# A change to a kernel

A Trainium2 kernel in raw Bass. Each change is traced through the code before it is run; then its result is given, and at the end why.

## The inputs

From the reference program:

~~~python
kernel_name = 'mk_macaron_d1_jaxref_r8_33ab12'
_drawn_inputs = setup_inputs
def setup_inputs(seed: int=0):
    np.random.seed(seed)
    _w = jnp.asarray
    def _L0_attn_setup():
        import jax, jax.numpy as jnp
        import numpy as np
        B, N, D = (4, 512, 128)
        EPS = 1e-05
        key = jax.random.key(seed)
        kx, kq, kk, kv, ka, kg, ko = jax.random.split(key, 7)
        s = D ** (-0.5)
        return {'x': jax.random.normal(kx, (B, N, D), dtype=jnp.float32), 'gamma': jnp.ones((D,), dtype=jnp.float32), 'wq': jax.random.normal(kq, (D, D), dtype=jnp.float32) * s, 'wk': jax.random.normal(kk, (D, D), dtype=jnp.float32) * s, 'wv': jax.random.normal(kv, (D, D), dtype=jnp.float32) * s, 'wa': jax.random.normal(ka, (D, 2 * D), dtype=jnp.float32) * s, 'wg': jax.random.normal(kg, (D, D), dtype=jnp.float32) * s, 'wo': jax.random.normal(ko, (D, D), dtype=jnp.float32) * s}
    _L0_attn_in = _L0_attn_setup()
    def _L0_ffn_setup():
        import jax, jax.numpy as jnp
        import numpy as np
        BLOCK = 16
        _GRID = jnp.array([0.0, 0.5, 1.0, 1.5, 2.0, 3.0, 4.0, 6.0], dtype=jnp.float32)
        _MID = jnp.array([0.25, 0.75, 1.25, 1.75, 2.5, 3.5, 5.0], dtype=jnp.float32)
        def fp4_quant_dequant(x):
            shape = x.shape
            xb = x.reshape(shape[:-1] + (shape[-1] // BLOCK, BLOCK))
            scale = jnp.max(jnp.abs(xb), axis=-1, keepdims=True) / 6.0
            scale = jnp.maximum(scale, jnp.float32(1e-12))
            xn = xb / scale
            idx = jnp.searchsorted(_MID, jnp.abs(xn))
            q = _GRID[idx] * jnp.sign(xn) * scale
            return q.reshape(shape)
        def fp4_linear(x, w):
            xq = fp4_quant_dequant(x)
            wq = fp4_quant_dequant(w)
            return jnp.einsum('bsk,nk->bsn', xq, wq)
        key = jax.random.key(seed)
        k1, k2, k3, k4 = jax.random.split(key, 4)
        H, I = (128, 352)
        x = jax.random.normal(k1, (4, 512, H), dtype=jnp.float32)
        w_gate = jax.random.normal(k2, (I, H), dtype=jnp.float32) * 0.02
        w_up = jax.random.normal(k3, (I, H), dtype=jnp.float32) * 0.02
        w_down = jax.random.normal(k4, (H, I), dtype=jnp.float32) * 0.02
        return {'x': x, 'w_gate': w_gate, 'w_up': w_up, 'w_down': w_down}
    _L0_ffn_in = _L0_ffn_setup()
    _d = {'L0_attn_x': _L0_attn_in['x'], 'L0_attn_gamma': _L0_attn_in['gamma'], 'L0_attn_wq': _L0_attn_in['wq'], 'L0_attn_wk': _L0_attn_in['wk'], 'L0_attn_wv': _L0_attn_in['wv'], 'L0_attn_wa': _L0_attn_in['wa'], 'L0_attn_wg': _L0_attn_in['wg'], 'L0_attn_wo': _L0_attn_in['wo'], 'L0_ffn_w_gate': _L0_ffn_in['w_gate'], 'L0_ffn_w_up': _L0_ffn_in['w_up'], 'L0_ffn_w_down': _L0_ffn_in['w_down']}
    _x0 = _d['L0_attn_x']
    _d['L0_attn_x'] = jax.random.normal(jax.random.fold_in(jax.random.key(seed), 1), (8, 256, 128), dtype=_x0.dtype)
    del _x0
    return _d
def setup_inputs(seed=0):
    import zlib
    import numpy as np
    out = dict(_drawn_inputs(seed))
    spreads = {'L0_attn_gamma': (1.0, 0.2)}
    factors = {'L0_ffn_w_gate': 4.936, 'L0_ffn_w_up': 4.626, 'L0_ffn_w_down': 4.722}
    for name, (base, spread) in spreads.items():
        noise = np.random.default_rng([zlib.crc32(name.encode()), seed]).standard_normal(out[name].shape)
        drawn = base * np.exp(spread * noise) if base else spread * noise
        out[name] = jnp.asarray(drawn.astype(out[name].dtype))
    for name, factor in factors.items():
        out[name] = (out[name] * factor).astype(out[name].dtype)
    return out
~~~

## The kernel

This version passes the check below. Parts that the changes do not touch are left out, as marked.

~~~python
from contextlib import ExitStack
import concourse.bass as bass
import numpy as np
from concourse import mybir
ALU = mybir.AluOpType
ACT = mybir.ActivationFunctionType
AX = mybir.AxisListType
F32 = mybir.dt.float32
BF16 = mybir.dt.bfloat16
P = 128
BANK = 512
BLOCK = 16
EPS = 1e-5
SIXTH = float(np.float32(1.0 / 6.0))
SCALE_MIN = 1e-12
TIE_DOWN = 1.0 + 2.0 ** -22
SQUARE_SCALE = float(2.0 ** 11 / np.sqrt(6.0))
MAGIC = float(2 ** 15 * round(4.0 / 3.0 * 2 ** 22 / 2 ** 15))
TO_INTEGER = float(1.5 * 2 ** 23)
TINY = 1e-18
def wait(eng, sem, value):
    if isinstance(value, int) and value <= 0:
        return
    eng.wait_ge(sem, value)
def macaron(nc, x, gamma, wq, wk, wv, wa, wg, wo, w_gate, w_up, w_down, out):
    B, N, D = x.shape
    I = w_gate.shape[0]
    assert D == P and N == 2 * P
    TILES = B * N // P
    PAIRS = TILES // 2
    XB = 2 * D // BLOCK
    HB = 2 * I // BLOCK
    PD = 2 * D
    PI = 2 * I
    CH = [(c, min(P, I - c)) for c in range(0, I, P)]
    NCH = len(CH)
    GU_COLS = 2 * NCH * D
    W_COLS = GU_COLS + I
    REST = CH[-1][1]
    LOADS = 4
    TL = TILES // LOADS
    CHUNK = BANK
    CHUNKS = B * N // CHUNK
    SEQS = CHUNK // N
    CHUNK_TILES = CHUNK // P
    x_v = x.rearrange("b (s p) d -> p (b s) d", p=P)
    out_v = out.rearrange("b (s p) d -> p (b s) d", p=P)
    with ExitStack() as ctx:
        def sb(name, shape, dt=F32):
            return ctx.enter_context(nc.sbuf_tensor(name, shape, dt))
        def sem(name):
            return ctx.enter_context(nc.semaphore(name))
        psum = ctx.enter_context(nc.psum_tensor("psum", [P, 8, BANK], F32))
        x_tok = sb("x_tok", [P, TILES, D])
# ... lines 55 to 64 left out
        w_sq = sb("w_sq", [P, W_COLS], BF16)
        w_round = sb("w_round", [P, W_COLS])
# ... lines 67 to 77 left out
        mean = sb("mean", [P, TILES])
        mean_var = sb("mean_var", [P, TILES, 2])
        norm_sq = sb("norm_sq", [P, TILES])
        norm_scale = sb("norm_scale", [P, TILES])
        x_norm = sb("x_norm", [P, 2, PD])
        x_amax = sb("x_amax", [P, 2, XB])
        x_nscale = sb("x_nscale", [P, 2, XB])
        x_inv = sb("x_inv", [P, 2, XB])
        x_val = sb("x_val", [P, 2, PD])
        x_sq = sb("x_sq", [P, 2, PD], BF16)
        x_round = sb("x_round", [P, 2, PD])
        x_fp4 = sb("x_fp4", [P, 2, PD])
        x_T = sb("x_T", [P, 2, PD])
        silu = sb("silu", [P, 2, 2, I])
        hid = sb("hid", [P, 2, PI])
        h_amax = sb("h_amax", [P, 2, HB])
        h_nscale = sb("h_nscale", [P, 2, HB])
        h_inv = sb("h_inv", [P, 2, HB])
        h_val = sb("h_val", [P, 2, PI])
        h_sq = sb("h_sq", [P, 2, PI], BF16)
        h_round = sb("h_round", [P, 2, PI])
        h_fp4 = sb("h_fp4", [P, 2, PI])
        h_T = sb("h_T", [P, 2, 2, NCH, P])
        L = B * N
# ... lines 102 to 120 left out
        GATE, UP, XT, HT, DOWN = 0, 2, 4, 5, 7
        A_RI, A_QK, A_VG, A_XT = 0, 2, 5, 4
        A_OUT = 0
# ... lines 124 to 141 left out
        w_amaxed = sem("w_amaxed")
        w_scaled = sem("w_scaled")
        w_inverse = sem("w_inverse")
        w_valued = sem("w_valued")
        w_squared = sem("w_squared")
        w_added = sem("w_added")
        w_rounded = sem("w_rounded")
# ... lines 149 to 154 left out
        pair_stated = [sem(f"pair_stated{t}") for t in range(2)]
        pair_varied = [sem(f"pair_varied{t}") for t in range(2)]
        norm_squared = sem("norm_squared")
        norm_ready = sem("norm_ready")
        x_normed = sem("x_normed")
        x_amaxed = sem("x_amaxed")
        x_scaled = sem("x_scaled")
        x_inverse = sem("x_inverse")
        x_valued = sem("x_valued")
        x_squared = sem("x_squared")
        x_added = sem("x_added")
        x_rounded = sem("x_rounded")
        x_fp4ed = sem("x_fp4ed")
        x_turned = sem("x_turned")
# ... lines 169 to 172 left out
        h_amaxed = sem("h_amaxed")
        h_scaled = sem("h_scaled")
        h_inverse = sem("h_inverse")
        h_valued = sem("h_valued")
        h_squared = sem("h_squared")
        h_added = sem("h_added")
        h_rounded = sem("h_rounded")
        h_fp4ed = sem("h_fp4ed")
        h_turned = sem("h_turned")
        h_T_ready = sem("h_T_ready")
        down_ready = sem("down_ready")
# ... lines 184 to 222 left out
        attn_added = sem("attn_added")
        def wait_apart(eng, sem, value):
            eng.wait_ge(consts, 1)
            eng.wait_ge(sem, value)
        def blocks(ap, n):
            return ap.rearrange("p (b k) -> p b k", k=BLOCK)
        def spread(ap, n):
            return ap.unsqueeze(2).to_broadcast([P, n, BLOCK])
        block = ctx.enter_context(nc.Block())
        @block.sync
        def _(sp):
            for n in range(LOADS):
                sp.dma_start(x_tok[:, n * TL:(n + 1) * TL, :], x_v[:, n * TL:(n + 1) * TL, :]).then_inc(x_in[n], 16)
            sp.dma_start(gamma_col[:, :], gamma.rearrange("(p o) -> p o", o=1)).then_inc(gamma_in, 16)
            for n, w in enumerate((wq, wk, wv, wg)):
                sp.dma_start(proj_raw[:, 2 + n, :], w).then_inc(proj_in, 16)
            sp.dma_start(proj_raw[:, 0:2, :], wa.rearrange("k (c n) -> k c n", c=2)).then_inc(proj_in, 16)
            sp.dma_start(wo_sb[:, :], wo).then_inc(proj_in, 16)
            with sp.Fori(0, PAIRS) as i:
                sp.wait_ge(ffn_added, PAIRS + 3 + i)
                sp.dma_start(out_v[:, bass.ds(2 * i, 2), :], x_tok[:, bass.ds(2 * i, 2), :]).then_inc(out_done, 16)
            sp.wait_ge(out_done, 16 * PAIRS)
        @block.tensor
        def _(pe):
            def turn_x(i, slot):
                pe.wait_ge(x_fp4ed, i + 1)
                wait(pe, x_T_ready, i)
                for t in range(2):
                    mm = nc.tensor.transpose(psum[:, XT, t * P:(t + 1) * P],
                                             x_fp4[:, slot, t * D:(t + 1) * D], ident[:, :])
                mm.then_inc(x_turned, 1)
            def gate_up_mm(i, slot):
                pe.wait_ge(x_T_ready, i + 1)
                wait(pe, hid_ready, i)
                for t in range(2):
                    nc.tensor.matmul(psum[:, GATE + t, 0:I], x_T[:, slot, t * P:(t + 1) * P], gate_T[:, :],
                                     start=True, stop=True)
                    mm = nc.tensor.matmul(psum[:, UP + t, 0:I], x_T[:, slot, t * P:(t + 1) * P], up_T[:, :],
                                          start=True, stop=True)
                mm.then_inc(gate_up, 1)
            def turn_h(i, slot):
                pe.wait_ge(h_fp4ed, i + 1)
                pe.wait_ge(h_T_ready, i + 1)
                for t in range(2):
                    for c, (at, n) in enumerate(CH):
                        mm = nc.tensor.transpose(psum[0:n, HT + t, c * P:(c + 1) * P],
                                                 h_fp4[:, slot, t * I + at:t * I + at + n], ident[:, :])
                mm.then_inc(h_turned, 1)
            def down_mm(i, slot):
                pe.wait_ge(h_T_ready, i + 2)
                pe.wait_ge(ffn_added, i + 2)
                for t in range(2):
                    for c, (at, n) in enumerate(CH):
                        mm = nc.tensor.matmul(psum[:, DOWN, t * D:(t + 1) * D],
                                              h_T[0:n, slot, t, c, :], down_T[0:n, c, :],
                                              start=(c == 0), stop=(c == NCH - 1))
                mm.then_inc(down_ready, 1)
            def ffn(first):
                def step(i, slot):
                    turn_h(i - 1, 1 - slot)
                    turn_x(i + 1, 1 - slot)
                    gate_up_mm(i + 1, 1 - slot)
                    down_mm(i - 1, 1 - slot)
                turn_x(first, 0)
                if first == 0:
                    pe.wait_ge(w_ready, 2)
                gate_up_mm(first, 0)
                turn_x(first + 1, 1)
                if first == 0:
                    turn_down_weights()
                gate_up_mm(first + 1, 1)
                if first == 0:
                    pe.wait_ge(w_ready, 4)
                    pe.wait_ge(ht_pad, 1)
                step(first + 1, 1)
                with pe.Fori((first + 2) // 2, (first + PAIRS - 2) // 2) as j:
                    for s in range(2):
                        step(2 * j + s, s)
                step(first + PAIRS - 2, 0)
                for s in range(2):
                    turn_h(first + PAIRS - 2 + s, s)
                    down_mm(first + PAIRS - 2 + s, s)
            def turn_down_weights():
                pe.wait_ge(w_fp4ed, 2)
                for c, (at, n) in enumerate(CH):
                    mm = nc.tensor.transpose(psum[0:n, DOWN, c * P:(c + 1) * P],
                                             w_raw[:, GU_COLS + at:GU_COLS + at + n], ident[:, :])
                mm.then_inc(w_turned, 1)
# ... lines 311 to 318 left out
            def turn_a(i, slot):
                pe.wait_ge(a_normed, 2 * i + 2)
                wait(pe, a_T_ready, i)
                for t in range(2):
                    mm = nc.tensor.transpose(psum[:, A_XT, t * P:(t + 1) * P],
                                             a_norm[:, slot, t * D:(t + 1) * D], ident[:, :])
                mm.then_inc(a_turned, 1)
# ... lines 326 to 363 left out
        def _(act):
            def square_weights(n, a, b):
                act.wait_ge(w_valued, n)
                nc.scalar.activation(w_sq[:, a:b], w_raw[:, a:b], ACT.Square, scale=SQUARE_SCALE).then_inc(w_squared, 1)
            def down_weights():
                square_weights(2, GU_COLS, W_COLS)
                act.wait_ge(w_turned, 3)
                nc.scalar.copy(down_T[:, 0:NCH - 1, :], psum[:, DOWN, 0:(NCH - 1) * P].rearrange("p (c n) -> p c n", n=D)
                               ).then_inc(w_ready, 1)
                nc.scalar.copy(down_T[0:REST, NCH - 1, :], psum[0:REST, DOWN, (NCH - 1) * P:NCH * P]).then_inc(w_ready, 1)
            def square_x(i, slot):
                act.wait_ge(x_valued, i + 1)
                nc.scalar.activation(x_sq[:, slot, :], x_val[:, slot, :], ACT.Square,
                                     scale=SQUARE_SCALE).then_inc(x_squared, 1)
            def copy_x(i, slot):
                act.wait_ge(x_turned, i + 1)
                wait(act, gate_up, i - 1)
                nc.scalar.copy(x_T[:, slot, :], xT_ps).then_inc(x_T_ready, 1)
            def silu_gate(i, slot):
                act.wait_ge(gate_up, i + 1)
                nc.scalar.activation(silu[:, slot, :, :], gate_ps, ACT.Silu).then_inc(silu_ready, 1)
            def square_h(i, slot):
                act.wait_ge(h_valued, i + 1)
                nc.scalar.activation(h_sq[:, slot, :], h_val[:, slot, :], ACT.Square,
                                     scale=SQUARE_SCALE).then_inc(h_squared, 1)
            def copy_h(i, slot):
                act.wait_ge(h_turned, i + 3)
                act.wait_ge(down_ready, i + 1)
                nc.scalar.copy(h_T[:, slot, :, :, :].rearrange("p t c k -> p t (c k)"), hT_ps).then_inc(h_T_ready, 1)
            def ffn(first):
                def step(i, slot):
                    copy_h(i - 1, 1 - slot)
                    copy_x(i + 1, 1 - slot)
                    square_h(i, slot)
                    square_x(i + 2, slot)
                    silu_gate(i + 1, 1 - slot)
                square_x(first, 0)
                copy_x(first, 0)
                square_x(first + 1, 1)
                copy_x(first + 1, 1)
                silu_gate(first, 0)
                if first == 0:
                    down_weights()
                square_h(first, 0)
                square_x(first + 2, 0)
                silu_gate(first + 1, 1)
                step(first + 1, 1)
                with act.Fori((first + 2) // 2, (first + PAIRS - 2) // 2) as j:
                    for s in range(2):
                        step(2 * j + s, s)
                last = first + PAIRS - 2
                copy_h(last - 1, 1)
                copy_x(last + 1, 1)
                square_h(last, 0)
                silu_gate(last + 1, 1)
                copy_h(last, 0)
                square_h(last + 1, 1)
                copy_h(last + 1, 1)
            act.dma_start(w_raw[:, 0:(NCH - 1) * D].rearrange("p (c k) -> p c k", k=D),
                          w_gate[0:(NCH - 1) * P, :].rearrange("(c p) k -> p c k", p=P)).then_inc(w_in, 16)
            act.dma_start(w_raw[0:REST, (NCH - 1) * D:NCH * D], w_gate[(NCH - 1) * P:I, :]).then_inc(w_in, 16)
# ... lines 425 to 436 left out
            def copy_a(i, slot):
                act.wait_ge(a_turned, i + 1)
                wait(act, projected, i - 1)
                nc.scalar.copy(a_T[:, slot, :], psum[:, A_XT, 0:PD]).then_inc(a_T_ready, 1)
            def take(i, slot):
                act.wait_ge(projected, i + 1)
                wait(act, kv_ready, i - 1)
                wait(act, q_gate_ready, i - 1)
                wait(act, radius2_ready, i - 1)
                nc.scalar.copy(qk[:, slot, :, :].rearrange("p h n -> p (h n)"), psum[:, A_QK + slot, :]).then_inc(qk_copied, 1)
                nc.scalar.activation(a_sq[:, slot, :, :].rearrange("p h n -> p (h n)"), psum[:, A_RI + slot, :],
                                     ACT.Square).then_inc(a_squared, 1)
                nc.scalar.activation(gate[:, slot, :], psum[:, A_VG + slot, N:2 * N], ACT.Silu).then_inc(gate_ready, 1)
# ... lines 450 to 479 left out
            for c in range(CHUNKS):
# ... lines 481 to 485 left out
                nc.scalar.activation(cosine[:, at], cosine[:, at], ACT.Sin, scale=float(-2 * np.pi),
                                     bias=half_pi[:, 0:1]).then_inc(cos_ready, 1)
            ffn(PAIRS)
        @block.gpsimd
        def _(pool):
            def layer_norm_scale(first, n, done, count):
                at = slice(first, first + n)
                pool.wait_ge(varied, done)
                nc.gpsimd.tensor_scalar(norm_sq[:, at], mean_var[:, at, 1], EPS, None, ALU.add).then_inc(norm_squared, 1)
                nc.gpsimd.tensor_copy(mean[:, at], mean_var[:, at, 0]).then_inc(norm_ready, 1)
                pool.wait_ge(norm_squared, count)
                nc.gpsimd.tensor_tensor(norm_scale[:, at], norm_sq[:, at], minus_half[:, 0:n], ALU.pow).then_inc(norm_ready, 1)
            def value_x(i, slot):
                pool.wait_ge(x_inverse, i + 1)
                nc.gpsimd.tensor_tensor(blocks(x_val[:, slot, :], XB), blocks(x_norm[:, slot, :], XB),
                                        spread(x_inv[:, slot, :], XB), ALU.mult).then_inc(x_valued, 1)
            def value_h(i, slot):
                pool.wait_ge(h_inverse, i + 1)
                nc.gpsimd.tensor_tensor(blocks(h_val[:, slot, :], HB), blocks(hid[:, slot, :], HB),
                                        spread(h_inv[:, slot, :], HB), ALU.mult).then_inc(h_valued, 1)
            def fp4_h(i, slot):
                pool.wait_ge(h_rounded, i + 1)
                pool.wait_ge(h_turned, i + 1)
                nc.gpsimd.tensor_tensor(blocks(h_fp4[:, slot, :], HB), blocks(h_round[:, slot, :], HB),
                                        spread(h_nscale[:, slot, :], HB), ALU.mult).then_inc(h_fp4ed, 1)
            def attn_norm_scale(i, slot, varied):
                at = bass.ds(2 * i, 2)
                wait_apart(pool, pair_varied[0], varied)
                wait_apart(pool, pair_varied[1], varied)
                nc.gpsimd.tensor_scalar(pair_sq[:, slot, :], pair_mean_var[:, slot, :, 1], D + EPS, EPS * EPS,
                                        ALU.mult, ALU.add).then_inc(norm_squared, 1)
                nc.gpsimd.tensor_copy(mean[:, at], pair_mean_var[:, slot, :, 0]).then_inc(norm_ready, 1)
                pool.wait_ge(norm_squared, i + 2)
                nc.gpsimd.tensor_tensor(norm_scale[:, at], pair_sq[:, slot, :], minus_half[:, 0:2], ALU.pow
                                        ).then_inc(norm_ready, 1)
            def ffn(first):
                value_x(first, 0)
                value_x(first + 1, 1)
                for s in range(2):
                    value_h(first + s, s)
                    value_x(first + s + 2, s)
                    fp4_h(first + s, s)
                with pool.Fori((first + 2) // 2, (first + PAIRS - 2) // 2) as j:
                    i = 2 * j
                    for s in range(2):
                        value_h(i + s, s)
                        value_x(i + s + 2, s)
                        if first == 0:
                            attn_norm_scale(i + s - 2, s, i + s + 1)
                        fp4_h(i + s, s)
                for s in range(2):
                    value_h(first + PAIRS - 2 + s, s)
                    if first == 0:
                        attn_norm_scale(PAIRS - 4 + s, s, PAIRS - 1 + s)
                    fp4_h(first + PAIRS - 2 + s, s)
                if first == 0:
                    for s in range(2):
                        attn_norm_scale(PAIRS - 2 + s, s, PAIRS + 1 + s)
            nc.gpsimd.memset(warm[:, :], 0.0).then_inc(warm_zero, 1)
            nc.gpsimd.memset(ident[:, :], 0.0).then_inc(ident_zero, 1)
            nc.gpsimd.memset(minus_half[:, :], -0.5).then_inc(consts, 1)
            nc.gpsimd.memset(half_pi[:, :], float(np.pi / 2)).then_inc(consts, 1)
            nc.gpsimd.memset(tiny[:, :], TINY).then_inc(consts, 1)
            nc.gpsimd.memset(zeros[:, :], 0.0).then_inc(consts, 1)
            pool.wait_ge(ident_zero, 1)
            nc.gpsimd.affine_select(out=ident[:, :], in_=ident[:, :], compare_op=ALU.not_equal, fill=1.0,
                                    base=0, pattern=[[-1, P]], channel_multiplier=1).then_inc(ident_ready, 1)
            pool.wait_ge(consts, 1)
            layer_norm_scale(0, TILES, TILES, 1)
            pool.wait_ge(gamma_in, 16)
# ... lines 556 to 581 left out
            def turn_kv(c):
                at = bass.ds(c * CHUNK, CHUNK)
                pool.wait_ge(sin_ready, c + 1)
                nc.gpsimd.tensor_tensor(y_half[:, at], kv[:, at], sine[:, at], ALU.mult).then_inc(kv_turned, 1)
                pool.wait_ge(cos_ready, c + 1)
                nc.gpsimd.tensor_tensor(denom[:, at], kv[:, at], cosine[:, at], ALU.mult).then_inc(kv_turned, 1)
            def sine_back(c):
                at = bass.ds(c * CHUNK, CHUNK)
                pool.wait_ge(scanned, 2 * c + 1)
                nc.gpsimd.tensor_tensor(y_half[:, at], sine[:, at], tangent[:, at], ALU.mult).then_inc(sin_back, 1)
# ... lines 592 to 600 left out
        def _(dve):
# ... lines 602 to 611 left out
            nc.vector.memset(w_raw[REST:P, (2 * NCH - 1) * D:2 * NCH * D], 0.0).then_inc(w_pad, 1)
            def tile_stats(t, t_slot, out, done):
                nc.vector.bn_stats(stats[:, t_slot, :], x_tok[:, bass.ds(t, 1), :].rearrange("p a b -> p (a b)")
                                   ).then_inc(stated, 1)
                dve.wait_ge(stated, done)
                nc.vector.bn_aggr(out, stats[:, t_slot, :]).then_inc(varied, 1)
            def normed(out, t):
                at = bass.ds(t, 1)
                return nc.vector.tensor_scalar(out, x_tok[:, at, :].rearrange("p a b -> p (a b)"),
                                               mean[:, at], norm_scale[:, at], ALU.subtract, ALU.mult)
            def scales(amax, nscale, inv, amaxed, scaled, inverse, done):
                dve.wait_ge(amaxed, done)
                nc.vector.tensor_scalar(nscale, amax, -SIXTH, -SCALE_MIN, ALU.mult, ALU.min).then_inc(scaled, 1)
                nc.vector.tensor_scalar(inv, amax, SIXTH * TIE_DOWN, SCALE_MIN * TIE_DOWN, ALU.mult, ALU.max
                                        ).then_inc(scaled, 1)
                dve.wait_ge(scaled, 2 * done)
                nc.vector.reciprocal(inv, inv).then_inc(inverse, 1)
            def scales_x(i, slot):
                dve.wait_ge(x_normed, 2 * i + 2)
                nc.vector.tensor_reduce(x_amax[:, slot, :], blocks(x_norm[:, slot, :], XB), AX.X, ALU.max,
                                        apply_absolute_value=True).then_inc(x_amaxed, 1)
                scales(x_amax[:, slot, :], x_nscale[:, slot, :], x_inv[:, slot, :], x_amaxed, x_scaled, x_inverse, i + 1)
            def rounding(out, sq, val, squared, added, rounded, done):
                dve.wait_ge(squared, done)
                nc.vector.scalar_tensor_tensor(out=out, in0=sq, scalar=MAGIC, in1=val, op0=ALU.add, op1=ALU.add
                                               ).then_inc(added, 1)
                dve.wait_ge(added, done)
                nc.vector.scalar_tensor_tensor(out=out, in0=sq, scalar=MAGIC, in1=out, op0=ALU.add, op1=ALU.subtract
                                               ).then_inc(rounded, 1)
            def round_x(i, slot):
                rounding(x_round[:, slot, :], x_sq[:, slot, :], x_val[:, slot, :], x_squared, x_added, x_rounded, i + 1)
                dve.wait_ge(x_rounded, i + 1)
                wait(dve, x_turned, i - 1)
                nc.vector.tensor_tensor(blocks(x_fp4[:, slot, :], XB), blocks(x_round[:, slot, :], XB),
                                        spread(x_nscale[:, slot, :], XB), ALU.mult).then_inc(x_fp4ed, 1)
            def hidden(i, slot):
                dve.wait_ge(silu_ready, i + 1)
                nc.vector.tensor_tensor(hid[:, slot, :].rearrange("p (t n) -> p t n", t=2), silu[:, slot, :, :], up_ps,
                                        ALU.mult).then_inc(hid_ready, 1)
                dve.wait_ge(hid_ready, i + 1)
                nc.vector.tensor_reduce(h_amax[:, slot, :], blocks(hid[:, slot, :], HB), AX.X, ALU.max,
                                        apply_absolute_value=True).then_inc(h_amaxed, 1)
            def scales_h(i, slot):
                scales(h_amax[:, slot, :], h_nscale[:, slot, :], h_inv[:, slot, :], h_amaxed, h_scaled, h_inverse, i + 1)
            def round_h(i, slot):
                rounding(h_round[:, slot, :], h_sq[:, slot, :], h_val[:, slot, :], h_squared, h_added, h_rounded, i + 1)
            def ffn(first):
                def enter(k, slot, norms):
                    dve.wait_ge(norm_ready, 2 * norms)
                    for t in range(2):
                        normed(x_norm[:, slot, t * D:(t + 1) * D], 2 * k + t).then_inc(x_normed, 1)
                    scales_x(first + k, slot)
                def leave(k, slot):
                    at = x_tok[:, bass.ds(2 * k, 2), :]
                    dve.wait_ge(down_ready, first + k + 3)
                    nc.vector.scalar_tensor_tensor(out=at, in0=down_ps.rearrange("p (t d) -> p t d", t=2),
                                                   scalar=0.5, in1=at, op0=ALU.mult, op1=ALU.add).then_inc(ffn_added, 1)
                def attn_stats(k, slot):
                    wait_apart(dve, ffn_added, k + 3)
                    for t in range(2):
                        nc.vector.bn_stats(stats[:, t, :], x_tok[:, bass.ds(2 * k + t, 1), :].rearrange("p a b -> p (a b)")
                                           ).then_inc(pair_stated[t], 1)
                    for t in range(2):
                        wait_apart(dve, pair_stated[t], k + 3)
                        nc.vector.bn_aggr(pair_mean_var[:, slot, t, :], stats[:, t, :]).then_inc(pair_varied[t], 1)
                def step(k, slot, norms=0, ahead=True, behind=2):
                    hidden(first + k, slot)
                    scales_h(first + k, slot)
                    if ahead:
                        enter(k + 2, slot, norms)
                    if behind > 1 and first == 0:
                        attn_stats(k - 2, slot)
                    round_h(first + k, slot)
                    if ahead:
                        round_x(first + k + 2, slot)
                    if behind > 0:
                        leave(k - 1, 1 - slot)
                base = 1 if first == 0 else PAIRS + 2
                per = 0 if first == 0 else 1
                enter(0, 0, base)
                enter(1, 1, base)
                round_x(first, 0)
                round_x(first + 1, 1)
                if first == 0:
                    weights_down()
                for s in range(2):
                    step(s, s, base + per, behind=s)
                with dve.Fori(1, PAIRS // 2 - 1) as j:
                    for s in range(2):
                        step(2 * j + s, s, base + per * (j + 1))
                for s in range(2):
                    step(PAIRS - 2 + s, s, ahead=False)
                if first == 0:
                    attn_stats(PAIRS - 2, 0)
                leave(PAIRS - 1, 1)
                if first == 0:
                    attn_stats(PAIRS - 1, 1)
            def weights(n, a, b):
                ba, bb = a // BLOCK, b // BLOCK
                w, amax, nscale, inv = w_raw[:, a:b], w_amax[:, ba:bb], w_nscale[:, ba:bb], w_inv[:, ba:bb]
                nc.vector.tensor_reduce(amax, blocks(w, bb - ba), AX.X, ALU.max, apply_absolute_value=True
                                        ).then_inc(w_amaxed, 1)
                scales(amax, nscale, inv, w_amaxed, w_scaled, w_inverse, n)
                dve.wait_ge(w_inverse, n)
                nc.vector.tensor_tensor(blocks(w, bb - ba), blocks(w, bb - ba), spread(inv, bb - ba), ALU.mult
                                        ).then_inc(w_valued, 1)
                rounding(w_round[:, a:b], w_sq[:, a:b], w, w_squared, w_added, w_rounded, n)
                dve.wait_ge(w_rounded, n)
                nc.vector.tensor_tensor(blocks(w, bb - ba), blocks(w_round[:, a:b], bb - ba), spread(nscale, bb - ba),
                                        ALU.mult).then_inc(w_fp4ed, 1)
            def weights_down():
                dve.wait_ge(wd_in, 16)
                weights(2, GU_COLS, W_COLS)
# ... lines 725 to 732 left out
            def norm_a(i, slot, first):
                dve.wait_ge(norm_ready, 2 * i + 4)
                if not first:
                    dve.wait_ge(a_turned, i - 1)
                for t in range(2):
                    normed(a_norm[:, slot, t * D:(t + 1) * D], 2 * i + t).then_inc(a_normed, 1)
# ... lines 739 to 827 left out
_INS = ["L0_attn_x", "L0_attn_gamma", "L0_attn_wq", "L0_attn_wk", "L0_attn_wv", "L0_attn_wa", "L0_attn_wg", "L0_attn_wo",
        "L0_ffn_w_gate", "L0_ffn_w_up", "L0_ffn_w_down"]
_OUTS = [((8, 256, 128), "float32")]
def kernel(**inputs):
# ... lines 832 to 837 left out
    for name in _INS:
        a = _np.ascontiguousarray(inputs[name])
        arrays[f"in_{name}_dram"] = a
        args.append(nc.dram_tensor(f"in_{name}_dram", a.shape, _mybir.dt.from_np(a.dtype), kind="ExternalInput").ap())
    for i, (shape, dtype) in enumerate(_OUTS):
        dt = _mybir.dt.from_np(_np.dtype(dtype))
        args.append(nc.dram_tensor(f"out_{i}_dram", shape, dt, kind="ExternalOutput").ap())
# ... lines 845 to 848 left out
~~~

## The check

Each version is built for the chip and then run in the instruction-level simulator with its race detector on. The run must end, and the outputs must be finite and agree with the reference within bounds. A version can fail by a data race, a semaphore race, a deadlock, NaN or inf, wrong values, a read of memory that it has not written, or a refusal by the build. The simulator fills memory that was never written with NaN and refuses most reads of bytes that still belong to an earlier tile.

## Change 1, to the kernel above

~~~diff
--- before.py
+++ after.py
@@ -78,6 +78,7 @@
         mean = sb("mean", [P, TILES])
         mean_var = sb("mean_var", [P, TILES, 2])
         norm_sq = sb("norm_sq", [P, TILES])
+        norm_shift = sb("norm_shift", [P, TILES])
         norm_scale = sb("norm_scale", [P, TILES])
         x_norm = sb("x_norm", [P, 2, PD])
         x_amax = sb("x_amax", [P, 2, XB])
@@ -155,6 +156,7 @@
         pair_stated = [sem(f"pair_stated{t}") for t in range(2)]
         pair_varied = [sem(f"pair_varied{t}") for t in range(2)]
         norm_squared = sem("norm_squared")
+        mean_turned = sem("mean_turned")
         norm_ready = sem("norm_ready")
         x_normed = sem("x_normed")
         x_amaxed = sem("x_amaxed")
@@ -224,6 +226,16 @@
         def wait_apart(eng, sem, value):
             eng.wait_ge(consts, 1)
             eng.wait_ge(sem, value)
+        def there(k):
+            return not isinstance(k, int) or 0 <= k < PAIRS
+        def steps(eng, first, step):
+            for k in range(2):
+                step(first + k, k, k)
+            with eng.Fori((first + 2) // 2, (first + PAIRS - 2) // 2) as j:
+                for s in range(2):
+                    step(2 * j + s, 2 * j + (s - first), s)
+            for k in range(PAIRS - 2, PAIRS + 2):
+                step(first + k, k, k % 2)
         def blocks(ap, n):
             return ap.rearrange("p (b k) -> p b k", k=BLOCK)
         def spread(ap, n):
@@ -278,30 +290,23 @@
                                               start=(c == 0), stop=(c == NCH - 1))
                 mm.then_inc(down_ready, 1)
             def ffn(first):
-                def step(i, slot):
-                    turn_h(i - 1, 1 - slot)
-                    turn_x(i + 1, 1 - slot)
-                    gate_up_mm(i + 1, 1 - slot)
-                    down_mm(i - 1, 1 - slot)
+                def step(i, k, slot):
+                    if there(k - 2):
+                        turn_h(i - 2, slot)
+                    if there(k + 1):
+                        turn_x(i + 1, 1 - slot)
+                        gate_up_mm(i + 1, 1 - slot)
+                    if there(k - 2):
+                        down_mm(i - 2, slot)
                 turn_x(first, 0)
                 if first == 0:
                     pe.wait_ge(w_ready, 2)
                 gate_up_mm(first, 0)
-                turn_x(first + 1, 1)
                 if first == 0:
                     turn_down_weights()
-                gate_up_mm(first + 1, 1)
-                if first == 0:
                     pe.wait_ge(w_ready, 4)
                     pe.wait_ge(ht_pad, 1)
-                step(first + 1, 1)
-                with pe.Fori((first + 2) // 2, (first + PAIRS - 2) // 2) as j:
-                    for s in range(2):
-                        step(2 * j + s, s)
-                step(first + PAIRS - 2, 0)
-                for s in range(2):
-                    turn_h(first + PAIRS - 2 + s, s)
-                    down_mm(first + PAIRS - 2 + s, s)
+                steps(pe, first, step)
             def turn_down_weights():
                 pe.wait_ge(w_fp4ed, 2)
                 for c, (at, n) in enumerate(CH):
@@ -371,6 +376,16 @@
                 nc.scalar.copy(down_T[:, 0:NCH - 1, :], psum[:, DOWN, 0:(NCH - 1) * P].rearrange("p (c n) -> p c n", n=D)
                                ).then_inc(w_ready, 1)
                 nc.scalar.copy(down_T[0:REST, NCH - 1, :], psum[0:REST, DOWN, (NCH - 1) * P:NCH * P]).then_inc(w_ready, 1)
+            def norm_x(i, k, slot, first):
+                if first == 0 and slot == 0 and isinstance(i, int):
+                    act.wait_ge(norm_ready, 2)
+                elif first > 0 and slot == 0:
+                    wait_apart(act, norm_ready, i + PAIRS + 4)
+                for t in range(2):
+                    at = bass.ds(2 * k + t, 1)
+                    nc.scalar.activation(x_norm[:, slot, t * D:(t + 1) * D], x_tok[:, at, :].rearrange("p a b -> p (a b)"),
+                                         ACT.Identity, scale=norm_scale[:, at], bias=norm_shift[:, at]
+                                         ).then_inc(x_normed, 1)
             def square_x(i, slot):
                 act.wait_ge(x_valued, i + 1)
                 nc.scalar.activation(x_sq[:, slot, :], x_val[:, slot, :], ACT.Square,
@@ -391,34 +406,28 @@
                 act.wait_ge(down_ready, i + 1)
                 nc.scalar.copy(h_T[:, slot, :, :, :].rearrange("p t c k -> p t (c k)"), hT_ps).then_inc(h_T_ready, 1)
             def ffn(first):
-                def step(i, slot):
-                    copy_h(i - 1, 1 - slot)
-                    copy_x(i + 1, 1 - slot)
-                    square_h(i, slot)
-                    square_x(i + 2, slot)
-                    silu_gate(i + 1, 1 - slot)
+                def step(i, k, slot):
+                    if there(k + 2):
+                        norm_x(i + 2, k + 2, slot, first)
+                    if there(k - 2):
+                        copy_h(i - 2, slot)
+                    if there(k + 1):
+                        copy_x(i + 1, 1 - slot)
+                    if there(k + 2):
+                        square_x(i + 2, slot)
+                    if there(k + 1):
+                        silu_gate(i + 1, 1 - slot)
+                    if there(k):
+                        square_h(i, slot)
+                norm_x(first, 0, 0, first)
+                norm_x(first + 1, 1, 1, first)
                 square_x(first, 0)
+                square_x(first + 1, 1)
                 copy_x(first, 0)
-                square_x(first + 1, 1)
-                copy_x(first + 1, 1)
                 silu_gate(first, 0)
                 if first == 0:
                     down_weights()
-                square_h(first, 0)
-                square_x(first + 2, 0)
-                silu_gate(first + 1, 1)
-                step(first + 1, 1)
-                with act.Fori((first + 2) // 2, (first + PAIRS - 2) // 2) as j:
-                    for s in range(2):
-                        step(2 * j + s, s)
-                last = first + PAIRS - 2
-                copy_h(last - 1, 1)
-                copy_x(last + 1, 1)
-                square_h(last, 0)
-                silu_gate(last + 1, 1)
-                copy_h(last, 0)
-                square_h(last + 1, 1)
-                copy_h(last + 1, 1)
+                steps(act, first, step)
             act.dma_start(w_raw[:, 0:(NCH - 1) * D].rearrange("p (c k) -> p c k", k=D),
                           w_gate[0:(NCH - 1) * P, :].rearrange("(c p) k -> p c k", p=P)).then_inc(w_in, 16)
             act.dma_start(w_raw[0:REST, (NCH - 1) * D:NCH * D], w_gate[(NCH - 1) * P:I, :]).then_inc(w_in, 16)
@@ -492,13 +501,22 @@
                 at = slice(first, first + n)
                 pool.wait_ge(varied, done)
                 nc.gpsimd.tensor_scalar(norm_sq[:, at], mean_var[:, at, 1], EPS, None, ALU.add).then_inc(norm_squared, 1)
-                nc.gpsimd.tensor_copy(mean[:, at], mean_var[:, at, 0]).then_inc(norm_ready, 1)
+                nc.gpsimd.tensor_scalar(norm_shift[:, at], mean_var[:, at, 0], -1.0, None, ALU.mult).then_inc(mean_turned, 1)
                 pool.wait_ge(norm_squared, count)
                 nc.gpsimd.tensor_tensor(norm_scale[:, at], norm_sq[:, at], minus_half[:, 0:n], ALU.pow).then_inc(norm_ready, 1)
+                pool.wait_ge(mean_turned, 1 if first + n == TILES and done == TILES else count - PAIRS)
+                pool.wait_ge(norm_ready, 2 * count - 1)
+                nc.gpsimd.tensor_tensor(norm_shift[:, at], norm_shift[:, at], norm_scale[:, at], ALU.mult
+                                        ).then_inc(norm_ready, 1)
             def value_x(i, slot):
                 pool.wait_ge(x_inverse, i + 1)
                 nc.gpsimd.tensor_tensor(blocks(x_val[:, slot, :], XB), blocks(x_norm[:, slot, :], XB),
                                         spread(x_inv[:, slot, :], XB), ALU.mult).then_inc(x_valued, 1)
+            def fp4_x(i, slot):
+                pool.wait_ge(x_rounded, i + 1)
+                wait(pool, x_turned, i - 1)
+                nc.gpsimd.tensor_tensor(blocks(x_fp4[:, slot, :], XB), blocks(x_round[:, slot, :], XB),
+                                        spread(x_nscale[:, slot, :], XB), ALU.mult).then_inc(x_fp4ed, 1)
             def value_h(i, slot):
                 pool.wait_ge(h_inverse, i + 1)
                 nc.gpsimd.tensor_tensor(blocks(h_val[:, slot, :], HB), blocks(hid[:, slot, :], HB),
@@ -519,28 +537,22 @@
                 nc.gpsimd.tensor_tensor(norm_scale[:, at], pair_sq[:, slot, :], minus_half[:, 0:2], ALU.pow
                                         ).then_inc(norm_ready, 1)
             def ffn(first):
-                value_x(first, 0)
-                value_x(first + 1, 1)
+                def step(i, k, slot):
+                    if there(k + 2):
+                        value_x(i + 2, slot)
+                    if there(k):
+                        value_h(i, slot)
+                    if there(k - 1):
+                        fp4_h(i - 1, 1 - slot)
+                    if there(k + 2):
+                        fp4_x(i + 2, slot)
+                    if there(k - 2) and first == 0:
+                        attn_norm_scale(i - 2, slot, i + 1)
                 for s in range(2):
-                    value_h(first + s, s)
-                    value_x(first + s + 2, s)
-                    fp4_h(first + s, s)
-                with pool.Fori((first + 2) // 2, (first + PAIRS - 2) // 2) as j:
-                    i = 2 * j
-                    for s in range(2):
-                        value_h(i + s, s)
-                        value_x(i + s + 2, s)
-                        if first == 0:
-                            attn_norm_scale(i + s - 2, s, i + s + 1)
-                        fp4_h(i + s, s)
+                    value_x(first + s, s)
                 for s in range(2):
-                    value_h(first + PAIRS - 2 + s, s)
-                    if first == 0:
-                        attn_norm_scale(PAIRS - 4 + s, s, PAIRS - 1 + s)
-                    fp4_h(first + PAIRS - 2 + s, s)
-                if first == 0:
-                    for s in range(2):
-                        attn_norm_scale(PAIRS - 2 + s, s, PAIRS + 1 + s)
+                    fp4_x(first + s, s)
+                steps(pool, first, step)
             nc.gpsimd.memset(warm[:, :], 0.0).then_inc(warm_zero, 1)
             nc.gpsimd.memset(ident[:, :], 0.0).then_inc(ident_zero, 1)
             nc.gpsimd.memset(minus_half[:, :], -0.5).then_inc(consts, 1)
@@ -619,51 +631,56 @@
                 at = bass.ds(t, 1)
                 return nc.vector.tensor_scalar(out, x_tok[:, at, :].rearrange("p a b -> p (a b)"),
                                                mean[:, at], norm_scale[:, at], ALU.subtract, ALU.mult)
-            def scales(amax, nscale, inv, amaxed, scaled, inverse, done):
-                dve.wait_ge(amaxed, done)
+            def block_amax(amax, src, n):
+                return nc.vector.tensor_reduce(amax, blocks(src, n), AX.X, ALU.max, apply_absolute_value=True)
+            def block_scale(amax, nscale, inv, scaled):
                 nc.vector.tensor_scalar(nscale, amax, -SIXTH, -SCALE_MIN, ALU.mult, ALU.min).then_inc(scaled, 1)
                 nc.vector.tensor_scalar(inv, amax, SIXTH * TIE_DOWN, SCALE_MIN * TIE_DOWN, ALU.mult, ALU.max
                                         ).then_inc(scaled, 1)
-                dve.wait_ge(scaled, 2 * done)
-                nc.vector.reciprocal(inv, inv).then_inc(inverse, 1)
-            def scales_x(i, slot):
+            def round_add(out, sq, val):
+                return nc.vector.scalar_tensor_tensor(out=out, in0=sq, scalar=MAGIC, in1=val, op0=ALU.add, op1=ALU.add)
+            def round_subtract(out, sq):
+                return nc.vector.scalar_tensor_tensor(out=out, in0=sq, scalar=MAGIC, in1=out, op0=ALU.add, op1=ALU.subtract)
+            def amax_x(i, slot):
                 dve.wait_ge(x_normed, 2 * i + 2)
-                nc.vector.tensor_reduce(x_amax[:, slot, :], blocks(x_norm[:, slot, :], XB), AX.X, ALU.max,
-                                        apply_absolute_value=True).then_inc(x_amaxed, 1)
-                scales(x_amax[:, slot, :], x_nscale[:, slot, :], x_inv[:, slot, :], x_amaxed, x_scaled, x_inverse, i + 1)
-            def rounding(out, sq, val, squared, added, rounded, done):
-                dve.wait_ge(squared, done)
-                nc.vector.scalar_tensor_tensor(out=out, in0=sq, scalar=MAGIC, in1=val, op0=ALU.add, op1=ALU.add
-                                               ).then_inc(added, 1)
-                dve.wait_ge(added, done)
-                nc.vector.scalar_tensor_tensor(out=out, in0=sq, scalar=MAGIC, in1=out, op0=ALU.add, op1=ALU.subtract
-                                               ).then_inc(rounded, 1)
-            def round_x(i, slot):
-                rounding(x_round[:, slot, :], x_sq[:, slot, :], x_val[:, slot, :], x_squared, x_added, x_rounded, i + 1)
-                dve.wait_ge(x_rounded, i + 1)
-                wait(dve, x_turned, i - 1)
-                nc.vector.tensor_tensor(blocks(x_fp4[:, slot, :], XB), blocks(x_round[:, slot, :], XB),
-                                        spread(x_nscale[:, slot, :], XB), ALU.mult).then_inc(x_fp4ed, 1)
+                block_amax(x_amax[:, slot, :], x_norm[:, slot, :], XB).then_inc(x_amaxed, 1)
+            def scale_x(i, slot):
+                dve.wait_ge(x_amaxed, i + 1)
+                wait(dve, x_fp4ed, i - 1)
+                block_scale(x_amax[:, slot, :], x_nscale[:, slot, :], x_inv[:, slot, :], x_scaled)
+            def invert_x(i, slot):
+                dve.wait_ge(x_scaled, 2 * i + 2)
+                nc.vector.reciprocal(x_inv[:, slot, :], x_inv[:, slot, :]).then_inc(x_inverse, 1)
+            def add_x(i, slot):
+                dve.wait_ge(x_squared, i + 1)
+                round_add(x_round[:, slot, :], x_sq[:, slot, :], x_val[:, slot, :]).then_inc(x_added, 1)
+            def subtract_x(i, slot):
+                dve.wait_ge(x_added, i + 1)
+                round_subtract(x_round[:, slot, :], x_sq[:, slot, :]).then_inc(x_rounded, 1)
             def hidden(i, slot):
                 dve.wait_ge(silu_ready, i + 1)
                 nc.vector.tensor_tensor(hid[:, slot, :].rearrange("p (t n) -> p t n", t=2), silu[:, slot, :, :], up_ps,
                                         ALU.mult).then_inc(hid_ready, 1)
+            def amax_h(i, slot):
                 dve.wait_ge(hid_ready, i + 1)
-                nc.vector.tensor_reduce(h_amax[:, slot, :], blocks(hid[:, slot, :], HB), AX.X, ALU.max,
-                                        apply_absolute_value=True).then_inc(h_amaxed, 1)
-            def scales_h(i, slot):
-                scales(h_amax[:, slot, :], h_nscale[:, slot, :], h_inv[:, slot, :], h_amaxed, h_scaled, h_inverse, i + 1)
-            def round_h(i, slot):
-                rounding(h_round[:, slot, :], h_sq[:, slot, :], h_val[:, slot, :], h_squared, h_added, h_rounded, i + 1)
+                block_amax(h_amax[:, slot, :], hid[:, slot, :], HB).then_inc(h_amaxed, 1)
+            def scale_h(i, slot):
+                dve.wait_ge(h_amaxed, i + 1)
+                wait(dve, h_fp4ed, i - 1)
+                block_scale(h_amax[:, slot, :], h_nscale[:, slot, :], h_inv[:, slot, :], h_scaled)
+            def invert_h(i, slot):
+                dve.wait_ge(h_scaled, 2 * i + 2)
+                nc.vector.reciprocal(h_inv[:, slot, :], h_inv[:, slot, :]).then_inc(h_inverse, 1)
+            def add_h(i, slot):
+                dve.wait_ge(h_squared, i + 1)
+                round_add(h_round[:, slot, :], h_sq[:, slot, :], h_val[:, slot, :]).then_inc(h_added, 1)
+            def subtract_h(i, slot):
+                dve.wait_ge(h_added, i + 1)
+                round_subtract(h_round[:, slot, :], h_sq[:, slot, :]).then_inc(h_rounded, 1)
             def ffn(first):
-                def enter(k, slot, norms):
-                    dve.wait_ge(norm_ready, 2 * norms)
-                    for t in range(2):
-                        normed(x_norm[:, slot, t * D:(t + 1) * D], 2 * k + t).then_inc(x_normed, 1)
-                    scales_x(first + k, slot)
-                def leave(k, slot):
+                def leave(i, k):
                     at = x_tok[:, bass.ds(2 * k, 2), :]
-                    dve.wait_ge(down_ready, first + k + 3)
+                    dve.wait_ge(down_ready, i + 3)
                     nc.vector.scalar_tensor_tensor(out=at, in0=down_ps.rearrange("p (t d) -> p t d", t=2),
                                                    scalar=0.5, in1=at, op0=ALU.mult, op1=ALU.add).then_inc(ffn_added, 1)
                 def attn_stats(k, slot):
@@ -674,48 +691,54 @@
                     for t in range(2):
                         wait_apart(dve, pair_stated[t], k + 3)
                         nc.vector.bn_aggr(pair_mean_var[:, slot, t, :], stats[:, t, :]).then_inc(pair_varied[t], 1)
-                def step(k, slot, norms=0, ahead=True, behind=2):
-                    hidden(first + k, slot)
-                    scales_h(first + k, slot)
-                    if ahead:
-                        enter(k + 2, slot, norms)
-                    if behind > 1 and first == 0:
+                def step(i, k, slot):
+                    if there(k):
+                        hidden(i, slot)
+                    if there(k + 2):
+                        amax_x(i + 2, slot)
+                    if there(k):
+                        amax_h(i, slot)
+                    if there(k + 2):
+                        scale_x(i + 2, slot)
+                    if there(k):
+                        scale_h(i, slot)
+                    if there(k + 2):
+                        invert_x(i + 2, slot)
+                    if there(k):
+                        invert_h(i, slot)
+                    if there(k - 1):
+                        add_h(i - 1, 1 - slot)
+                    if there(k + 2):
+                        add_x(i + 2, slot)
+                    if there(k - 1):
+                        subtract_h(i - 1, 1 - slot)
+                    if there(k - 2):
+                        leave(i - 2, k - 2)
+                    if there(k + 2):
+                        subtract_x(i + 2, slot)
+                    if there(k - 2) and first == 0:
                         attn_stats(k - 2, slot)
-                    round_h(first + k, slot)
-                    if ahead:
-                        round_x(first + k + 2, slot)
-                    if behind > 0:
-                        leave(k - 1, 1 - slot)
-                base = 1 if first == 0 else PAIRS + 2
-                per = 0 if first == 0 else 1
-                enter(0, 0, base)
-                enter(1, 1, base)
-                round_x(first, 0)
-                round_x(first + 1, 1)
+                for stage in (amax_x, scale_x, invert_x, add_x, subtract_x):
+                    for s in range(2):
+                        stage(first + s, s)
                 if first == 0:
                     weights_down()
-                for s in range(2):
-                    step(s, s, base + per, behind=s)
-                with dve.Fori(1, PAIRS // 2 - 1) as j:
-                    for s in range(2):
-                        step(2 * j + s, s, base + per * (j + 1))
-                for s in range(2):
-                    step(PAIRS - 2 + s, s, ahead=False)
-                if first == 0:
-                    attn_stats(PAIRS - 2, 0)
-                leave(PAIRS - 1, 1)
-                if first == 0:
-                    attn_stats(PAIRS - 1, 1)
+                steps(dve, first, step)
             def weights(n, a, b):
                 ba, bb = a // BLOCK, b // BLOCK
                 w, amax, nscale, inv = w_raw[:, a:b], w_amax[:, ba:bb], w_nscale[:, ba:bb], w_inv[:, ba:bb]
-                nc.vector.tensor_reduce(amax, blocks(w, bb - ba), AX.X, ALU.max, apply_absolute_value=True
-                                        ).then_inc(w_amaxed, 1)
-                scales(amax, nscale, inv, w_amaxed, w_scaled, w_inverse, n)
+                block_amax(amax, w, bb - ba).then_inc(w_amaxed, 1)
+                dve.wait_ge(w_amaxed, n)
+                block_scale(amax, nscale, inv, w_scaled)
+                dve.wait_ge(w_scaled, 2 * n)
+                nc.vector.reciprocal(inv, inv).then_inc(w_inverse, 1)
                 dve.wait_ge(w_inverse, n)
                 nc.vector.tensor_tensor(blocks(w, bb - ba), blocks(w, bb - ba), spread(inv, bb - ba), ALU.mult
                                         ).then_inc(w_valued, 1)
-                rounding(w_round[:, a:b], w_sq[:, a:b], w, w_squared, w_added, w_rounded, n)
+                dve.wait_ge(w_squared, n)
+                round_add(w_round[:, a:b], w_sq[:, a:b], w).then_inc(w_added, 1)
+                dve.wait_ge(w_added, n)
+                round_subtract(w_round[:, a:b], w_sq[:, a:b]).then_inc(w_rounded, 1)
                 dve.wait_ge(w_rounded, n)
                 nc.vector.tensor_tensor(blocks(w, bb - ba), blocks(w_round[:, a:b], bb - ba), spread(nscale, bb - ba),
                                         ALU.mult).then_inc(w_fp4ed, 1)
~~~

### Trace

1. The hunks in order.
- New SBUF `norm_shift` [P, TILES], 64 bytes per partition, and new semaphore `mean_turned`.
- `there` and `steps`: shared driver for steps k = 0..PAIRS+1.
- PE `ffn`: turn_h and down_mm now trail by two pairs; turn_x(1) and gate_up_mm(1) move into step 0.
- ACT: new `norm_x` writes `x_norm` from x_tok, norm_scale and norm_shift; its steps are reordered.
- Pool: `layer_norm_scale` makes norm_shift; `fp4_x` moves here from DVE; new step order.
- DVE: scales and rounding are split into stages; add_h and subtract_h trail by one pair, leave by two; `enter` is gone.
- `weights` inlines the old `scales` and `rounding`.

2. Loop ranges. x is (8, 256, 128), so TILES = 16, PAIRS = 8, LOADS = 4 and CHUNKS = 4. For first = 0, `Fori((first + 2) // 2, (first + PAIRS - 2) // 2)` gives j = 1, 2, so k = 2..5. For first = 8, j = 5, 6 and k = `2 * j + (s - first)` = 2..5. Inside the loop `there` is always true. It needs k+2 <= 7 (5+2 = 7) and k-2 >= 0. The tail runs k = 6, 7, 8, 9: the x stages stop at k+2 = 8, hidden at 8, add_h covers 7 at k = 8, leave covers 7 at k = 9. Every pair is handled once on all engines.

3. norm_ready counts. The first call gives pow = 1 and shift = 2, and waits `2 * count - 1` = 1. `mean_turned` waits 1 since done == TILES. Eight attn_norm_scale calls bring norm_ready to 18. The later call sites are left out, but the old DVE waits (base 10, then 11, 12, 13, doubled) show four calls of two increments each. norm_squared then makes count = 10 + c. The call for chunk c waits norm_ready 19 + 2c, which its pow produces, and mean_turned 2 + c, which is 1 + (c + 1). Both agree. ACT waits `i + PAIRS + 4`: i = 8, 10, 12, 14 gives 20, 22, 24, 26. Each covers the four tiles of two pairs, so slot 1 needs no wait of its own.

4. Is `norm_x` legal and is its input written? The Trainium skill's ScalarE page allows scale and bias as [128,1] pointer operands, computing func(scale*in + bias). norm_shift is -mean*norm_scale, so the value matches (x - mean)*scale up to rounding. x_tok is complete, because norm_ready follows `varied`. `mean` is no longer written by layer_norm_scale. Its printed reader, norm_a, waits `2 * i + 4`, which attn_norm_scale(i), the writer of `mean`, supplies.

5. Does norm_x(i) overwrite x_norm[slot] too early? Readers of i-2 are amax_x and value_x. ACT already ran square_x(i-2), whose `x_valued` wait implies value_x(i-2), which waited for x_inverse and so for amax_x. Closed. attn_norm_scale rewrites norm_scale of pair k-2 only after leave(k-2), downstream of norm_x(k-2).

6. The x buffers. x_nscale, x_round and x_inv of i-2 are released by `wait(dve, x_fp4ed, i - 1)`: i = 2 waits 1, i = 9 waits 8. That also implies subtract_x(i-2), so x_sq and x_val are free before invert_x(i) lets value_x(i) start. x_fp4 is protected by x_turned i-1 and x_T by gate_up i-1. Transposes into XT wait x_T_ready i, so bank 4 has one user at a time.

7. The h buffers with the added lag. hidden(i) rewrites hid[slot]; DVE's add_h(i-2) in step i-1 waited for h_squared, hence value_h(i-2). value_h(i) rewrites h_val after h_inverse(i), issued after scale_h(i) waited h_fp4ed i-1, hence after add_h and subtract_h of i-2. That wait frees h_sq, h_round and h_nscale too. fp4_h waits `h_turned` i+1. The printed waits for copy_h (i+3) imply two initial increments, so i+1 means turn_h(i-2) is done. down_mm(i) waits h_T_ready i+2 and ffn_added i+2; leave waits down_ready i+3. None of these depends on the lag.

8. pair_mean_var[slot]. attn_stats(k-2) overwrites what attn_norm_scale(k-4) read at the end of Pool step k-2. Is it ordered?
- At k <= 5, DVE's add_x(k+2) waits on value_x(k+2), first in Pool step k.
- At k = 6, 7, 8, add_h(k-1) waits on value_h(k-1), in Pool step k-1.
- At k = 9, DVE has only leave(7), which needs down_mm(7), copy_h(7), turn_h(7) and fp4_h(7). The last is in Pool step 8, after attn_norm_scale(5) in step 7.

The Pool reads before these points are in queue order. The Trainium skill warns that Q7 cores are not mutually barriered, but an instruction completes only when all eight cores are done, and each core takes its instructions in order. So the later completion covers the earlier reads. Closed.

9. Deadlock at the start. DVE amax/scale/invert for 0 and 1, then add_x(0), add_x(1), subtract. ACT does square_x(0), square_x(1) before copy_x(0), so add_x(1) is met. Pool then does fp4_x(0) and fp4_x(1). PE turn_x(0), gate_up_mm(0); silu(0); ACT squares the down weights; DVE weights_down finishes; PE turns them; w_ready reaches 4. ht_pad's writer is left out. Step 0: PE turns x1; gate_up_mm(1) needs hidden(0), whose silu is done. DVE invert_x(2) releases value_x(2), then square_x(2) and add_x(2). value_h(0) precedes square_h(0). No cycle.

10. Deadlock in a middle trip, k = 2. hidden(2) needs silu(2) from ACT step 1. PE turn_h(0) needs fp4_h(0), made in Pool step 1 after subtract_h(0) in DVE step 1. ACT copy_h(0) follows turn_h(0); copy_x(3) follows turn_x(3); PE gate_up_mm(3) needs hidden(2), then down_mm(0) releases leave(0). subtract_x(4) comes after leave(0), and Pool's fp4_x(4) waits for it. PE's down_mm(0) needs neither. attn_norm_scale(0) waits pair_varied 3, given by attn_stats(0). No cycle.

11. Deadlock in the tail. k = 7: PE turn_h(5), down_mm(5). k = 8: add_h(7) needs square_h(7) from ACT step 7; fp4_h(7) follows. k = 9: turn_h(7), copy_h(7), down_mm(7), leave(7). `ffn_added` ends at 18 = PAIRS + 3 + 7, what SP's last trip asks.

12. Transition and PSUM. Attention banks 0 to 6 follow PE's down_mm(7), which implies hidden(7), silu(7) and copy_h(7). turn_down_weights uses bank 7, copied out before w_ready 4, before any down_mm.

13. Removed helpers. Printed `weights` inlines its old order with waits n and 2n. Whether left-out lines still call `scales` or `rounding` cannot be seen.

14. Weighing: no fault followed from any printed line. The riskiest new access is attn_stats(7) on pair_mean_var at k = 9, closed by `dve.wait_ge(down_ready, i + 3)` through fp4_h(7). Residual risk lies in slight rounding shifts near fp4 ties and in unseen lines. The forecast is a pass.

Verdict before the run: it passes the check (chance of passing: 83 in 100).

### Result

The version passed the check.

## Why change 1 passed

A near version deadlocked:

~~~text
DeadlockException: Deadlock detected!
simulate(): machine quiescent with 38 timeline(s) still parked — deadlock:
  core 0 I-1090: parked on SemWait { wait: SyncWait { sync_type: semaphore, id: 143, ant_name: Some("x_rounded"), wait_mode: sem_ge_imm, wait_value: Some(1), wait_reg: None }, receive_overhead_ns: 35 }
  core 0 I-1520: parked on SemWait { wait: SyncWait { sync_type: semaphore, id: 141, ant_name: Some("x_squared"), wait_mode: sem_ge_imm, wait_value: Some(2), wait_reg: None }, receive_overhead_ns: 7 }
[cut]
~~~

From that version to this one:

~~~diff
--- before.py
+++ after.py
@@ -423,6 +423,6 @@
                 norm_x(first + 1, 1, 1, first)
                 square_x(first, 0)
+                square_x(first + 1, 1)
                 copy_x(first, 0)
-                square_x(first + 1, 1)
                 silu_gate(first, 0)
                 if first == 0:
@@ -551,4 +551,5 @@
                 for s in range(2):
                     value_x(first + s, s)
+                for s in range(2):
                     fp4_x(first + s, s)
                 steps(pool, first, step)
~~~

DVE's start runs each stage for both pairs, `for stage in (amax_x, scale_x, invert_x, add_x, subtract_x):`, so `add_x(1)`, waiting for `x_squared` 2, stands before `subtract_x(0)`. Two lines make this safe. Pool issues both `value_x(first + s, s)` before any `fp4_x(first + s, s)`, and ACT issues `square_x(first + 1, 1)` before `copy_x(first, 0)`.

The near version broke both. Its Pool put `fp4_x(0)`, waiting for `x_rounded` 1, ahead of `value_x(1)`; `subtract_x(0)` was behind `add_x(1)`, which needs `square_x(1)` and so `value_x(1)`. Its ACT put `copy_x(0)` ahead of `square_x(1)`, and `copy_x(0)` needs `turn_x(0)`, hence `fp4_x(0)`. The parked waits carry exactly those values: I-1090 on `x_rounded` 1 is likely Pool's `fp4_x(0)`, I-1520 on `x_squared` 2 likely DVE's `add_x(1)`. By the code, either order alone closes a cycle (not run singly).

The kernel before the change was protected by `round_x(first, 0)`: DVE finished pair 0 through `x_fp4ed` before waiting for `x_squared` 2. The rule comes from the code: each engine meets its waits in queue order.

On a chip. No chip run of this version is shown, and a pass in the simulator leaves that open.

The trace in hindsight. The forecast was right. Step 9 decided it: "ACT does square_x(0), square_x(1) before copy_x(0), so add_x(1) is met" names the ACT half. The Pool half is only implied by "Pool then does fp4_x(0) and fp4_x(1)"; that `value_x(1)` must precede `fp4_x(0)` is not said. Step 14 ranks `pair_mean_var` as riskiest, while the near run broke at the start-up order. Recounted: `norm_ready` 18, then 19 + 2c; ACT waits 20, 22, 24, 26; `ffn_added` 18.

Steps 3, 7 and 12 lean on left-out lines for the chunk calls, the initial increments and the attention's bank use; step 9 leaves `ht_pad` open, and step 13 leaves open later callers of `scales` and `rounding`. The pass settles these for the simulator only.

To carry over. When one engine's per-item chain is regrouped into stages over two items and part of it moves to another queue, list the start-up order on every engine. Check that no queue waits for item 0's late stage before issuing item 1's early stage, which the regrouped engine now needs first.
